# A change to a kernel

A Trainium2 kernel in raw Bass. Each change is traced through the code before it is run; then its result is given, and at the end why.

## The inputs

The reference program's inputs, by name, type and shape:

~~~text
x: float32 [3125, 128]
src: int32 [103125]
dst: int32 [103125]
edge_attr_64: float32 [103125, 64]
L0_gnn_W1: float32 [128, 128]
L0_gnn_b1: float32 [128]
L0_gnn_W2: float32 [128, 128]
L0_gnn_b2: float32 [128]
L1_gnn_W_in: float32 [128, 128]
L1_gnn_b_in: float32 [128]
L1_gnn_W_out: float32 [128, 128]
L1_gnn_b_out: float32 [128]
L1_gnn_w_ih: float32 [384, 256]
L1_gnn_w_hh: float32 [384, 128]
L1_gnn_b_ih: float32 [384]
L1_gnn_b_hh: float32 [384]
L2_gnn_u: float32 [64, 64]
L2_gnn_w1: float32 [256, 256]
L2_gnn_b1: float32 [256]
L2_gnn_w2: float32 [256, 256]
L2_gnn_b2: float32 [256]
L2_gnn_w3: float32 [256, 128]
L2_gnn_b3: float32 [128]
L3_gnn_Ws0: float32 [128, 256]
L3_gnn_Wn0: float32 [128, 256]
L3_gnn_b0: float32 [256]
L3_gnn_Ws1: float32 [256, 128]
L3_gnn_Wn1: float32 [256, 128]
L3_gnn_b1: float32 [128]
~~~

## The kernel

This version passes the check below. Parts that the changes do not touch are left out, as marked.

~~~python
from contextlib import ExitStack
import concourse.bass as bass
from concourse import mybir
F32 = mybir.dt.float32
F32R = mybir.dt.float32r
BF16 = mybir.dt.bfloat16
FP16 = mybir.dt.float16
U8 = mybir.dt.uint8
I32 = mybir.dt.int32
ALU = mybir.AluOpType
ACT = mybir.ActivationFunctionType
AX = mybir.AxisListType
N = 3125
E = 103125
D = 128
DE = 64
LO, HI = 125, 25
# ... lines 18 to 25 left out
QL = 126
# ... lines 27 to 42 left out
CH = 392
NC = 8
NP = CH * NC
# ... lines 46 to 57 left out
FLAG_FROM = 13
# ... lines 59 to 63 left out
def gnn_program(nc, x, src, dst, edge_attr, p, out):
    with ExitStack() as ctx:
# ... lines 66 to 71 left out
        xT = sb("xT", [D, NP], F32)
        eaT = sb("eaT", [D, NP], F32)
        rowb = sb("rowb", [D, NP], F32)
        wa = sb("wa", [D, HI * D], F32)
        wb = sb("wb", [D, HI * D], F32)
# ... lines 77 to 87 left out
        mean_w = sb("mean_w", [D, 1], F32)
        cols = sb("cols", [D, 32], F32)
# ... lines 90 to 105 left out
        bank = [ctx.enter_context(nc.psum_tensor(f"bank{i}", [128, 512], F32)) for i in range(8)]
# ... lines 107 to 110 left out
        before = free[:, 0:GP * NS * 2].bitcast(BF16).rearrange("p (g b) -> p g b", g=GP)
# ... lines 112 to 160 left out
        one_bf = wb[:, 6 * TE * DE:6 * TE * DE + 1].bitcast(BF16)[:, 0:1]
        upper = [a[:, :].bitcast(BF16).rearrange("p (w h) -> p w h", h=2) for a in oh_dst_row]
        ea_in = [a[:, r * TE * DE:(r + 1) * TE * DE].rearrange("p (j f) -> p j f", j=TE)
                 for a, n in ((wb, 6), (rowb[:, 2 * nd:], RE - 6)) for r in range(n)]
        w_order = [f"wih{i}" for i in range(6)] + [f"whh{i}" for i in range(3)]
        wt = {n: wl1[:, (i + 3) * D:(i + 4) * D] for i, n in enumerate(w_order)}
        gate_w = wl1[:, 3 * D:9 * D]
        gate_pairs = gate_w.rearrange("p (g k n) -> p g k n", g=3, k=2)
        wt["L0_gnn_W1"], wt["L0_gnn_W2"] = wl3[:, 0:D], wl3[:, D:2 * D]
# ... lines 170 to 176 left out
        ws1 = wl3[:, 512:768].rearrange("p (k n) -> p k n", k=2)
        wn1 = wl3[:, 768:1024].rearrange("p (k n) -> p k n", k=2)
        def late(h, a, n):
            return counts_all[:, h, RAW_AT + 4 * a:RAW_AT + 4 * (a + n)].bitcast(F32)
        bias_w = late(22, 0, 2 * D).rearrange("p (k n) -> p k n", k=2)
        BIAS_AT, PARTS = 96, 3
        bias_rows = slice(BIAS_AT, BIAS_AT + 2 * PARTS)
        bias_f = eaT[bias_rows, 0:3 * D]
        bias_part = wb[bias_rows, 14 * D:17 * D].bitcast(BF16)[:, 0:3 * D]
        bias_bf = wl1[bias_rows, 0:3 * D].bitcast(BF16)[:, 0:3 * D]
        has_edges = eaT[bias_rows, :].bitcast(BF16)[:, 0:NP]
        edge_rows = eaT[bias_rows, :].bitcast(BF16)[:, NP:2 * NP]
        raw_ih = counts_all[:, 19:22, RAW_AT:RAW_AT + 8 * D].bitcast(F32)
        raw_hh = counts_all[:, 19:22, RAW_AT + 8 * D:RAW_AT + 12 * D].bitcast(F32)
        raw = [late(18, 0, D), late(18, D, D)] + [late(19 + w // 2, w % 2 * D, D) for w in range(6)] + [late(19 + g, 2 * D, D) for g in range(3)]
        C_B1, C_B2, C_BIH, C_BHH, C_L2B1, C_L2B2, C_L2B3, C_L3B0, C_L3B1, C_U, C_L2BU = \
            0, 1, 2, 5, 8, 10, 12, 13, 15, 16, 17
        C_BR, C_BZ, C_EPS = 19, 20, 21
        C_BN, C_BF, FOLD_AT = 28, 29, 400
        C_BIN, C_BOUT, C_MIN, C_MOUT, C_MID, C_LOW = 22, 23, 24, 25, 26, 27
# ... lines 197 to 202 left out
        g_bad = small[:, 6:7]
# ... lines 204 to 206 left out
        g_flag_lists = small[0:1, 4:5].bitcast(I32)
# ... lines 208 to 243 left out
        def chunk(c):
            return slice(c * CH, (c + 1) * CH) if isinstance(c, int) else bass.ds(c * CH, CH)
# ... lines 246 to 323 left out
        def wait_back_all(eng, i, k=NGR - 1):
            for b in {k, max(k - 1, 0)}:
                wait_back(eng, i, b)
# ... lines 327 to 352 left out
        def flag_of_odd(eng):
            eng.wait_ge(s["flag_odd"], 2)
            return eng.value_load(g_flag_odd, min_val=0, max_val=1)
# ... lines 356 to 358 left out
        def flag_of_lists(eng):
            eng.wait_ge(s["flag_lists"], 2)
            return eng.value_load(g_flag_lists, min_val=0, max_val=1)
        def general_sources(pool, k, taken, after):
            source, target = GENERAL[k]
            with pool.If(taken):
# ... lines 365 to 373 left out
                else:
# ... lines 375 to 381 left out
                    nc.gpsimd.nop().then_inc(g_sem(k, "table_made"), 1)
                pool.wait_ge(g_sem(k, "table_made"), 2 * turn(k) + 2)
                with pool.Fori(0, EPP) as j:
# ... lines 385 to 389 left out
                    elif source != "ones":
                        pool.dma_start(g_idx, source.rearrange("(p e) -> p e", p=LO)[:, bass.ds(j, 1)]).then_inc(g_loaded[k], 16)
                        pool.wait_ge(g_loaded[k], j * 32 + 32)
                        pool.nop().then_inc(s["g_idx_seen"], 1)
# ... lines 394 to 416 left out
        def general_products(pe, k, taken, after, again=None):
# ... lines 418 to 446 left out
        def _(sp):
# ... lines 448 to 461 left out
            for e in range(NE):
# ... lines 463 to 473 left out
                if e >= X_FROM and (e - X_FROM) % X_EVERY == 0 and (e - X_FROM) // X_EVERY <= PAIRS:
                    h = (e - X_FROM) // X_EVERY * 2
                    a, n = h * LO, min(2, HI - h)
                    sp.dma_start(wa[:LO, h * D:(h + n) * D], x[a:a + n * LO, :].rearrange("(p r) f -> p (r f)", r=n)).then_inc(s["x_in"], 16)
            deg_row = deg_d.rearrange("(a n) -> a n", a=1)
            sent = SENT * 2 * LO
            sp.wait_ge(s["ea_kept"], -(-sent // (EW * EB)))
            sp.dma_start(deg_row[:, 0:sent], eaT[DE:DE + 1, 0:sent]).then_inc(s["deg_out"], 16)
# ... lines 482 to 486 left out
            with sp.If(flag_of_lists(sp)):
                sp.wait_ge(s["a_kept"], 1)
                sp.dma_start(deg_d.rearrange("(a n) -> a n", a=1), eaT[DE:DE + 1, :]).then_inc(s["deg_again"], 16)
                sp.wait_ge(s["deg_again"], 16)
                degrees_to_tiles(s["deg_again"])
            sp.wait_ge(s["fold_kept"], 3)
            sp.wait_ge(s["bias_split"], 4)
            sp.dma_start(gate_w_d, gate_w).then_inc(s["ws_out"], 16)
            sp.dma_start(eaT[DE:2 * DE, :], eaT[0:DE, :]).then_inc(s["ea_twice"], 16)
# ... lines 496 to 501 left out
            sp.wait_ge(s["gates_done"], 4 * NC - 2)
            sp.dma_start(l2w2, p["L2_gnn_w2"].rearrange("(k p) n -> p k n", k=2)).then_inc(s["l2w_in"], 16)
            with sp.If(flag_of_odd(sp)):
                sp.wait_ge(s["gates_done"], 4 * NC)
                sp.dma_start(eaT[DE:2 * DE, :], eaT[0:DE, :]).then_inc(s["ea_twice"], 16)
# ... lines 507 to 516 left out
            with sp.If(flag_of(sp)):
                sp.wait_ge(s["g_redo"], R_NODES + 8)
                for k, (g, n) in enumerate(GROUPS):
                    sp.dma_start(rows_of_out(k), wb[:LO, g * D:(g + n) * D]).then_inc(s["out_again"], 16)
                sp.wait_ge(s["out_again"], 16 * NGR)
        @block.gpsimd
        def _(pool):
# ... lines 524 to 532 left out
            nc.gpsimd.memset(mean_w[:, :], 1.0 / D).then_inc(s["const_made"], 1)
            nc.gpsimd.memset(cols[:, C_EPS:C_EPS + 1], EPS).then_inc(s["const_made"], 1)
            nc.gpsimd.memset(g_bad, 0.0)
            nc.gpsimd.memset(ones_bf, 1.0).then_inc(s["const_made"], 1)
            nc.gpsimd.memset(eaT[:, N:NP], 0.0).then_inc(s["pad_made"], 1)
# ... lines 538 to 556 left out
            for q in range(NQ):
                pool.wait_ge(s["idx_made"], q + 1)
                for k, ids in enumerate((dst, src)):
                    nc.gpsimd.indirect_dma_start(lists_i[:, (2 * q + k) * SLOTS:(2 * q + k + 1) * SLOTS], None, ids.rearrange("(e a) -> e a", a=1),
                                                 bass.IndirectOffsetOnAxis(list_idx[:QL, q:q + 1], 0)).then_inc(list_in[q], 16)
# ... lines 562 to 581 left out
        def _(act):
# ... lines 583 to 601 left out
            act.dma_start(wt["L0_gnn_W2"], p["L0_gnn_W2"]).then_inc(s["w_in"], 16)
            act.wait_ge(s["const_made"], 7)
            nc.scalar.activation(small[:, 10:11], mean_w[:, :], ACT.Copy)
            def keep_lists(q):
# ... lines 606 to 608 left out
                nc.scalar.activation(lo_list[:, a:b, :], turned[0].rearrange("p j c -> p c j")[:, 0:QL, :], ACT.Copy).then_inc(s["list_kept"], 1)
# ... lines 610 to 628 left out
            def keep_edges(g):
                ne = len(edge_blocks(g))
                act.wait_ge(s["apart_made"], g + 1)
                nc.scalar.activation(eaT[0:DE + 1, EB * g * EW:(EB * g + ne) * EW], bank[5 + g % 2][0:DE + 1, FOLDED_AT:FOLDED_AT + ne * EW], ACT.Copy).then_inc(s["ea_kept"], 1)
            xn = wa[:LO, :].rearrange("p (h f) -> p h f", h=HI)
            def keep_x(i):
                g, n = GROUPS[i]
                act.wait_ge(s["xt_made"], i + 1)
                nc.scalar.activation(at_nodes(xT[:, g * LO:(g + n) * LO], n), by_node(bank[7][:, 0:n * LO], n), ACT.Copy).then_inc(s["xt_kept"], 1)
# ... lines 638 to 641 left out
            def keep_fold(i):
                if i < 3:
# ... lines 644 to 646 left out
                    if i == 2:
                        nc.scalar.activation(cols[:, C_BF:C_BF + 3], bank[7][:, FOLD_AT:FOLD_AT + 3], ACT.Copy).then_inc(s["fold_kept"], 1)
# ... lines 649 to 651 left out
                if i == 3:
                    nc.scalar.activation(bias_f, bank[7][bias_rows, 0:3 * D], ACT.Copy).then_inc(s["bias_kept"], 1)
                else:
                    g, n = ((0, 4), (4, 2))[i - 4]
                    nc.scalar.activation(wl1[:, (3 + g) * D:(3 + g + n) * D], bank[7][:, 0:n * D], ACT.Copy).then_inc(s["fold_kept"], 1)
# ... lines 657 to 695 left out
            def widen_set(q, pair, h, u):
# ... lines 697 to 699 left out
                nc.scalar.activation(set_buffer(u, m), counts[:, SETS[u][0]:sum(SETS[u]), chunk(c)], ACT.Copy).then_inc(s["set_a_ready"], 1)
# ... lines 701 to 712 left out
            def deviations(i, part):
                n = n_place(i, part)
                act.wait_ge(s["norm_var"], parts_until(i, part))
                nc.scalar.activation(n["sd"], n["var"], ACT.Sqrt, bias=cols[:LO, C_EPS:C_EPS + 1], scale=1.0 / D).then_inc(s["norm_sd"], 1)
# ... lines 717 to 727 left out
            def keep_back(i, k):
                g, n = GROUPS[k]
                act.wait_ge(s["norm_back"], NGR * i + k + 1)
                nc.scalar.activation(at_nodes(xT[:, g * LO:(g + n) * LO], n), by_node(bank[BACK_BANK[i][k]][:, 0:n * LO], n), ACT.Copy).then_inc(s["xt_a"], 1)
# ... lines 732 to 746 left out
            def hidden_state(c, done):
                nc.scalar.activation(wa[:, chunk(c)], wb[:, chunk(c)], ACT.Relu, bias=cols[:, C_B1:C_B1 + 1]).then_inc(s[done], 1)
            for c in range(1, NC):
                widen_set(0, c // 2, c % 2, 1)
                act.wait_ge(s["sum_kept"], c)
# ... lines 752 to 762 left out
            act.wait_ge(s["sum_kept"], NC)
# ... lines 764 to 778 left out
            with act.If(taken):
                act.wait_ge(s["g_redo"], R_TILES + 4)
                nc.scalar.activation(n_whole("sd")[:, 0:20], n_whole("var")[:, 0:20], ACT.Sqrt, bias=cols[:LO, C_EPS:C_EPS + 1], scale=1.0 / D).then_inc(s["g_redo"], 1)
# ... lines 782 to 802 left out
            for c in range(NC):
                act.wait_ge(s["gates_done"], 4 * c + 1)
                if c >= 2:
                    act.wait_ge(s["gate_y"], c - 1)
                nc.scalar.activation(gate_place(c, 0), bank[0][:, 0:CH], ACT.Sigmoid, bias=cols[:, C_BR:C_BR + 1]).then_inc(s["gate_r"], 1)
                act.wait_ge(s["gates_done"], 4 * c + 2)
                nc.scalar.activation(gate_place(c, 1), bank[1][:, 0:CH], ACT.Sigmoid, bias=cols[:, C_BZ:C_BZ + 1], scale=-1.0).then_inc(s["gate_z"], 1)
# ... lines 810 to 814 left out
                nc.scalar.activation(gate_place(c, 3), gate_place(c, 2), ACT.Tanh, bias=cols[:, C_BN:C_BN + 1]).then_inc(s["gate_n"], 1)
# ... lines 816 to 881 left out
            with act.If(taken):
                act.wait_ge(s["g_redo"], R_NODES + 4)
                nc.scalar.activation(n_whole("sd"), n_whole("var"), ACT.Sqrt, bias=cols[:LO, C_EPS:C_EPS + 1], scale=1.0 / D).then_inc(s["g_redo"], 1)
        @block.vector
        def _(dve):
# ... lines 887 to 890 left out
            nc.vector.tensor_scalar(last_dst, g_last, 0.5, 1.0 / BW, ALU.add, ALU.mult).then_inc(s["dve_w"], 1)
            dve.wait_ge(s["dve_w"], landed.next())
            def compare(q0, q1):
                for g in range(GP):
                    nc.vector.tensor_scalar(before[:, g, q0:q1], block_no[:, q0:q1], last_dst[:, g:g + 1], None, ALU.is_gt).then_inc(s["before_made"], 1)
            def list_starts(q):
                b, at_q = (0, 0) if q == 0 else (1, Q_AT[q] - QL)
                nc.vector.scalar_tensor_tensor(picked[:, q * QL:(q + 1) * QL], bank[b][:QL, at_q:at_q + QL], float(GE), ident[:QL, :QL],
                                               ALU.mult, ALU.mult, accum_out=first_edge[:, q:q + 1]).then_inc(s["dve_w"], 1)
                dve.wait_ge(s["dve_w"], landed.next())
                nc.vector.tensor_scalar(list_idx[:QL, q:q + 1], first_edge[:, q:q + 1], float(E - SLOTS), None, ALU.min).then_inc(s["idx_made"], 1)
            def edge_starts(b):
# ... lines 903 to 905 left out
                nc.vector.tensor_scalar(starts_f[:, e0:e1], bank[b][0:1, first:q1 - q0:BW], float(GE), float(E - ECAP), ALU.mult, ALU.min).then_inc(s["dve_w"], 1)
# ... lines 907 to 910 left out
            def make_lists(q):
# ... lines 912 to 914 left out
                nc.vector.tensor_scalar(half_i, l_src, -0.5, 0.5, ALU.add, ALU.mult).then_inc(s["dve_w"], 1)
                nc.vector.tensor_scalar(hi_i, l_src, 0.5 - LO, 0.5 / LO, ALU.add, ALU.mult).then_inc(s["dve_w"], 1)
                nc.vector.tensor_scalar(dst_25, l_dst, float(HI), key_base[:QL, q:q + 1], ALU.mult, ALU.add).then_inc(s["dve_w"], 1)
# ... lines 918 to 921 left out
                nc.vector.scalar_tensor_tensor(dst_25, hi_i, 2.0, dst_25, ALU.mult, ALU.add).then_inc(s["dve_w"], 1)
# ... lines 923 to 927 left out
                nc.vector.scalar_tensor_tensor(src_odd, half_i, -2.0, l_src, ALU.mult, ALU.add).then_inc(s["dve_w"], 1)
                nc.vector.scalar_tensor_tensor(list_bf[:, q % 2, 0, :], hi_i, -float(LO), half_i, ALU.mult, ALU.add).then_inc(s["list_made"], 1)
# ... lines 930 to 938 left out
            nc.vector.tensor_tensor(unsorted, dst_i, dst_next, ALU.is_gt).then_inc(s["dve_w"], 1)
            dve.wait_ge(s["dve_w"], landed.n + 1)
            nc.vector.tensor_reduce(g_bad[:LO, :], unsorted, AX.X, ALU.max).then_inc(s["dve_w"], 1)
# ... lines 942 to 951 left out
            nc.vector.scalar_tensor_tensor(spans[:, 1:NE + 1], ends_f[:, 1:NE + 1], float(GE), starts_f[:, 0:NE], ALU.mult, ALU.subtract).then_inc(s["dve_w"], 1)
# ... lines 953 to 958 left out
            nc.vector.scalar_tensor_tensor(g_bad[0:1, :], g_most[0:1, :], float(ECAP), g_bad[0:1, :], ALU.is_gt, ALU.max).then_inc(s["dve_w"], 1)
            landed.next()
            for g in range(NGP):
                r, n = g % 2, blocks_of(g)
                b0 = g * GB
                dve.wait_ge(s["list_kept"], 2 * min((b0 + n - 1) // QL, NQ - 1) + 2)
# ... lines 965 to 983 left out
                if g == NQ:
                    nc.vector.tensor_tensor(crowded[:QL, :], lists_i.rearrange("p (q s) -> p q s", q=NQ)[:, :, SLOTS - 1], past_block[:QL, :],
                                            ALU.is_lt).then_inc(s["dve_w"], 1)
                    dve.wait_ge(s["dve_w"], landed.next())
                    nc.vector.scalar_tensor_tensor(crowded[:QL, :], list_idx[:QL, :], float(E - SLOTS), crowded[:QL, :], ALU.is_ge, ALU.is_lt).then_inc(s["dve_w"], 1)
                    dve.wait_ge(s["dve_w"], landed.next())
                    nc.vector.tensor_tensor(past_two[:QL, :], lists_i.rearrange("p (q s) -> p q s", q=NQ)[:, :, D], past_two[:QL, :],
                                            ALU.is_lt).then_inc(s["dve_w"], 1)
                    dve.wait_ge(s["dve_w"], landed.next())
                    nc.vector.tensor_tensor(crowded[:QL, :], crowded[:QL, :], past_two[:QL, :], ALU.max).then_inc(s["dve_w"], 1)
                    dve.wait_ge(s["dve_w"], landed.next())
# ... lines 995 to 1001 stand in the diff
                ne = len(es)
                dve.wait_ge(dst_ready[g % 3], 16 * sum(len(edge_blocks(i)) for i in range(g % 3, g + 1, 3)))
                if g >= 2:
                    dve.wait_ge(s["ea_made"], EB * (g - 1))
                r0 = es[0] % RD
                nc.vector.scalar_tensor_tensor(oh_dst[r][:, 0:ne * TE, :],
                                               dst_e[:, r0:r0 + ne, :].rearrange("p e (j a) -> p (e j) a", a=1).to_broadcast([128, ne * TE, EW]), -float(EB * g * EW),
# ... lines 1009 to 1014 left out
            nc.vector.memset(xT[:, N:NP], 0.0).then_inc(s["pads_made"], 1)
# ... lines 1016 to 1019 left out
            general_one_hots(dve, 0, bad_lists, lambda c: nc.vector.tensor_copy(eaT[0:DE + 1, chunk(c)], bank[c][0:DE + 1, 0:CH]))
# ... lines 1021 to 1028 left out
            nc.vector.tensor_scalar(g_most[:LO, :], g_most[:LO, :], 120.0, None, ALU.is_gt).then_inc(s["dve_w"], 1)
            landed.next()
            dve.wait_ge(s["dve_w"], landed.next())
            nc.vector.tensor_tensor(g_any[:QL, :], g_most[:QL, :], g_bad[:QL, :], ALU.max).then_inc(s["flag_part"], 1)
            dve.wait_ge(s["sqrt_made"], 1)
            nc.vector.tensor_tensor(dis_col[:, :], dis_col[:, :], dis_tmp[:, :], ALU.mult).then_inc(s["dve_w"], 1)
# ... lines 1035 to 1037 left out
            def scaled_nodes(*groups):
                for g, n in [GROUPS[k] for k in groups]:
                    nc.vector.tensor_tensor(xn[:, g:g + n, :], xn[:, g:g + n, :],
                                            dis_col[:, g:g + n].rearrange("p (h a) -> p h a", a=1).to_broadcast([LO, n, D]),
                                            ALU.mult).then_inc(s["nodes_made"], 1)
            def low_nodes(*groups):
                for i in groups:
                    g, n = GROUPS[i]
                    dve.wait_ge(s["f_hi_made"], i + 1)
                    nc.vector.tensor_tensor(f_lo[:, g:g + n, :], xn[:, g:g + n, :], f_hi[:, g:g + n, :].bitcast(F32),
                                            ALU.subtract).then_inc(s["f_lo_made"], 1)
            scaled_nodes(0)
            dve.wait_ge(s["flag_made"], 1)
            nc.vector.tensor_scalar(g_flag, bank[3][0:1, 0:1], 0.0, None, ALU.is_gt).then_inc(s["flag_made"], 1)
            scaled_nodes(1)
            def conv(q, pair, off, u):
                m = off * 3 + u // 2
                dve.wait_ge(s["set_d_used"], pair * 6 + (24 * q + m + 1))
                nc.vector.tensor_copy(set_buffer(u, m), counts[:, SETS[u][0]:sum(SETS[u]), chunk(pair * 2 + off)]).then_inc(s["set_d_ready"], 1)
# ... lines 1057 to 1061 left out
            nc.vector.tensor_tensor(dis_rest, dis_col[:, :], dis_part[:, 0, :], ALU.subtract).then_inc(s["dis_split"], 1)
# ... lines 1063 to 1065 left out
            nc.vector.tensor_tensor(dis_part[:, 2, :], dis_rest, dis_part[:, 1, :], ALU.subtract).then_inc(s["dis_split"], 1)
# ... lines 1067 to 1070 left out
            scaled_nodes(2, 3)
            low_nodes(2)
            conv(0, 0, 0, 2)
            low_nodes(3)
            scaled_nodes(4)
# ... lines 1076 to 1082 stand in the diff
                nc.vector.tensor_reduce(cols[:, C_MID:C_MID + 1], ident[:, BIAS_AT:BIAS_AT + 2 * PARTS].rearrange("p (k n) -> p k n", k=2)[:, :, 1:3], AX.XY, ALU.add)
# ... lines 1084 to 1095 stand in the diff
                    if squared:
                        nc.vector.tensor_tensor(rowb[:, chunk(c)], rowb[:, chunk(c)], rowb[:, chunk(c)], ALU.mult).then_inc(s["rowb_sq"], 1)
                        dve.wait_ge(s["rowb_sq"], c + 1)
                    dve.wait_ge(s["set_d_used"], pair * 6 + (24 * q + 3 * off + 3 + 2))
                    kept = dest(c) if callable(dest) else dest[:, chunk(c)]
                    nc.vector.tensor_tensor(kept, bank[off][:, 0:CH], rowb[:, chunk(c)], ALU.mult).then_inc(s["sum_kept"], 1)
                def body(pair, last):
                    for h in range(2):
                        if first_last or h or not isinstance(pair, int) or pair:
                            conv(q, pair, h, 4)
                        ahead = not (last and h == 1)
                        if ahead:
                            conv(q, pair, h + 1, 0)
                        elif then is not None:
                            conv(then, 0, 0, 0)
                        if early is not None:
                            early(pair * 2 + h)
                        keep(pair, h)
                        if ahead:
                            conv(q, pair, h + 1, 2)
                        if more is not None:
                            dve.wait_ge(s["sum_kept"], pair * 2 + (NC * q + h + 1))
# ... lines 1118 to 1125 left out
            def lower_halves(i, groups=range(NGR)):
                for k in groups:
                    g, n = GROUPS[k]
                    dve.wait_ge(s["f_hi_made"], i * NGR + k + 1)
                    nc.vector.tensor_tensor(f_lo[:, g:g + n, :], bank[4 + k % 4][:LO, 0:n * D].rearrange("p (h f) -> p h f", h=n),
                                            f_hi[:, g:g + n, :].bitcast(F32), ALU.subtract).then_inc(s["f_lo_made"], 1)
# ... lines 1132 to 1140 left out
            def variances(i, part):
# ... lines 1142 to 1148 left out
                nc.vector.tensor_tensor(n["gap"], n["gap"], n["gap"], ALU.mult).then_inc(s["dve_w"], 1)
                dve.wait_ge(s["dve_w"], landed.next())
                nc.vector.scalar_tensor_tensor(n["var"], n["gap"], D / 4.0, n["var"], ALU.mult, ALU.add).then_inc(s["norm_var"], 1)
            def scales(i, part):
# ... lines 1153 to 1156 left out
                nc.vector.scalar_tensor_tensor(n["shift"], n["sum"], -0.5, n["scale"], ALU.mult, ALU.mult).then_inc(s["norm_scale"], 1)
# ... lines 1158 to 1168 left out
            def keep_back(i, k):
                g, n = GROUPS[k]
                dve.wait_ge(s["norm_back"], NGR * i + k + 1)
                nc.vector.tensor_copy(at_nodes(xT[:, g * LO:(g + n) * LO], n), by_node(bank[BACK_BANK[i][k]][:, 0:n * LO], n)).then_inc(s["xt_d"], 1)
            def low_part(i, q, k):
                g, n = GROUPS[k]
                dve.wait_ge(s["f_hi_made"], q * NGR + k + 1)
                nc.vector.tensor_tensor(f_lo[:, g:g + n, :], z_group(i, k), f_hi[:, g:g + n, :].bitcast(F32), ALU.subtract).then_inc(s["f_lo_made"], 1)
# ... lines 1177 to 1203 left out
            def all_looked():
# ... lines 1205 to 1213 left out
                nc.vector.tensor_scalar(g_flag_odd, bank[2][0:1, 0:1], 0.0, None, ALU.is_gt).then_inc(s["flag_odd"], 1)
# ... lines 1215 to 1218 left out
            def state_times_factor(c, kept, done):
                dve.wait_ge(s[kept], c + 1)
                nc.vector.tensor_tensor(wa[:, chunk(c)], wa[:, chunk(c)], rowb[:, chunk(c)], ALU.mult).then_inc(s[done], 1)
            def states_again():
                nc.vector.tensor_copy(set_buffer(0, 0), counts[:, SETS[0][0]:sum(SETS[0]), chunk(0)])
                for c in range(NC - 1):
                    state_times_factor(c, "fm_again", "fm_again_f")
            def early_states(c):
                look(0, c)
# ... lines 1228 to 1235 stand in the diff
                    state_times_factor(c - 1, "fm_kept", "fm_more")
            flags = []
            neighbour_sum(0, wb, then=1, unrolled=True, early=early_states)
            taken = flags[0]
            dve.wait_ge(s["sum_kept"], NC)
            sum_times_factor(1, wb, states_again)
# ... lines 1242 to 1246 left out
            def with_input(c):
                return nc.vector.scalar_tensor_tensor(wa[:, chunk(c)], wb[:, chunk(c)], cols[:, C_B2:C_B2 + 1], xT[:, chunk(c)], ALU.add, ALU.add)
            def general_with_input(c):
                nc.vector.tensor_tensor(wb[:, chunk(c)], bank[c][:, 0:CH], rowb[:, chunk(c)], ALU.mult).then_inc(s["g_redo"], 1)
# ... lines 1251 to 1267 left out
            def input_added(c):
                nc.vector.scalar_tensor_tensor(wa[:, chunk(c)], tmp[:, 2, :], cols[:, C_B2:C_B2 + 1], xT[:, chunk(c)], ALU.add, ALU.add).then_inc(s["y_made"], 1)
            neighbour_sum(1, lambda c: tmp[:, 2, :], input_added, 2, unrolled=True, early=first_norm)
            general_one_hots(dve, 2, taken, general_with_input)
            with dve.If(taken):
                nc.vector.tensor_copy(set_buffer(0, 0), counts[:, SETS[0][0]:sum(SETS[0]), chunk(0)]).then_inc(s["g_redo"], 1)
# ... lines 1274 to 1287 left out
                nc.vector.tensor_tensor(gap, gap, gap, ALU.mult).then_inc(s["g_redo"], 1)
                dve.wait_ge(s["g_redo"], R_TILES + 3)
                nc.vector.scalar_tensor_tensor(var, gap, D / 4.0, var, ALU.mult, ALU.add).then_inc(s["g_redo"], 1)
# ... lines 1291 to 1293 left out
                nc.vector.scalar_tensor_tensor(shift, total, -0.5, scale, ALU.mult, ALU.mult).then_inc(s["g_redo"], 1)
# ... lines 1295 to 1321 left out
            dve.wait_ge(s["fold_kept"], 3)
            nc.vector.tensor_tensor(cols[:, C_BR:C_BZ + 1], cols[:, C_BIH:C_BIH + 2], cols[:, C_BHH:C_BHH + 2], ALU.add).then_inc(s["dve_w"], 1)
            nc.vector.tensor_tensor(cols[:, C_BN:C_BN + 1], cols[:, C_BIH + 2:C_BIH + 3], cols[:, C_BF + 2:C_BF + 3], ALU.add)
            dve.wait_ge(s["dve_w"], landed.next())
            nc.vector.tensor_tensor(cols[:, C_BR:C_BZ + 1], cols[:, C_BR:C_BZ + 1], cols[:, C_BF:C_BF + 2], ALU.add).then_inc(s["dve_w"], 1)
            dve.wait_ge(s["dve_w"], landed.next())
            nc.vector.tensor_scalar(cols[:, C_BZ:C_BZ + 1], cols[:, C_BZ:C_BZ + 1], -1.0, None, ALU.mult).then_inc(s["dve_w"], 1)
# ... lines 1329 to 1331 left out
            odd_kind = flag_of_odd(dve)
            general_one_hots(dve, 4, odd_kind, lambda c: nc.vector.tensor_copy(wb[:, chunk(c)], bank[c][:, 0:CH]))
            with dve.If(odd_kind):
                dve.wait_ge(s["ea_twice"], 16)
                nc.vector.tensor_scalar(edge_rows, rowb[bias_rows, :], cols[bias_rows, C_MIN:C_MIN + 1], None, ALU.mult).then_inc(s["odd_w"], 1)
                dve.wait_ge(s["odd_w"], 1)
                nc.vector.scalar_tensor_tensor(edge_rows, wb[bias_rows, 0:NP], cols[bias_rows, C_MOUT:C_MOUT + 1], edge_rows, ALU.mult, ALU.add).then_inc(s["odd_w"], 1)
                dve.wait_ge(s["odd_w"], 2)
                nc.vector.tensor_scalar(wb[:, 0:NP], wb[:, 0:NP], 1.0, None, ALU.max).then_inc(s["odd_w"], 1)
                dve.wait_ge(s["odd_w"], 3)
                nc.vector.reciprocal(wb[:, 0:NP], wb[:, 0:NP]).then_inc(s["odd_w"], 1)
# ... lines 1343 to 1345 left out
                nc.vector.tensor_tensor(cols[:, C_BR:C_BZ + 1], cols[:, C_BIH:C_BIH + 2], cols[:, C_BHH:C_BHH + 2], ALU.add).then_inc(s["odd_w"], 1)
                dve.wait_ge(s["odd_w"], 5)
                nc.vector.tensor_scalar(cols[:, C_BZ:C_BZ + 1], cols[:, C_BZ:C_BZ + 1], -1.0, None, ALU.mult).then_inc(s["odd_w"], 1)
# ... lines 1349 to 1351 left out
            for c in range(NC):
                dve.wait_ge(s["gates_done"], 4 * c + 3)
                dve.wait_ge(s["gate_r"], c + 1)
                nc.vector.scalar_tensor_tensor(gate_place(c, 2), bank[3][:, 0:CH], cols[:, C_BHH + 2:C_BHH + 3], gate_place(c, 0), ALU.add, ALU.mult).then_inc(s["gate_h"], 1)
                if c == 6:
                    scales(1, 0)
                dve.wait_ge(s["gates_done"], 4 * c + 4)
# ... lines 1359 to 1362 left out
                if c == 5:
                    variances(1, 0)
                    dve.wait_ge(s["l2_bias"], 1)
                    nc.vector.tensor_tensor(cols[:, C_L2BU:C_L2BU + 2], cols[:, C_L2B1:C_L2B1 + 2], bank[7][:, 0:2], ALU.add).then_inc(s["bu_made"], 1)
# ... lines 1367 to 1372 left out
                nc.vector.tensor_tensor(gate_place(c, 0), gate_place(c, 3), xT[:, chunk(c)], ALU.subtract).then_inc(s["dve_w"], 1)
                dve.wait_ge(s["dve_w"], landed.next())
                nc.vector.tensor_tensor(gate_place(c, 0), gate_place(c, 0), gate_place(c, 1), ALU.mult).then_inc(s["dve_w"], 1)
                dve.wait_ge(s["dve_w"], landed.next())
                nc.vector.scalar_tensor_tensor(wa[:, chunk(c)], xT[:, chunk(c)], 2.0, gate_place(c, 0), ALU.mult, ALU.add).then_inc(s["gate_y"], 1)
# ... lines 1378 to 1441 left out
            def general_with_state(c):
                nc.vector.tensor_tensor(wa[:, chunk(c)], bank[c][:, 0:CH], rowb[:, chunk(c)], ALU.mult).then_inc(s["g_redo"], 1)
# ... lines 1444 to 1460 left out
            def result(c):
                nc.vector.tensor_tensor(wa[:, chunk(c)], wa[:, chunk(c)], tmp[:, 1 + c % 2, :], ALU.add).then_inc(s["y_made"], 1)
# ... lines 1463 to 1469 left out
            with dve.If(taken):
                for c in range(NC):
                    dve.wait_ge(s["g_redo"], R_SUMS + NC)
                    nc.vector.scalar_tensor_tensor(wa[:, chunk(c)], bank[c][:, 0:CH], cols[:, C_L3B1:C_L3B1 + 1], wa[:, chunk(c)], ALU.add, ALU.add).then_inc(s["g_redo"], 1)
# ... lines 1474 to 1485 left out
                nc.vector.tensor_tensor(n_whole("gap"), n_whole("gap"), n_whole("gap"), ALU.mult).then_inc(s["g_redo"], 1)
                dve.wait_ge(s["g_redo"], R_NODES + 3)
                nc.vector.scalar_tensor_tensor(n_whole("var"), n_whole("gap"), D / 4.0, n_whole("var"), ALU.mult, ALU.add).then_inc(s["g_redo"], 1)
# ... lines 1489 to 1491 left out
                nc.vector.scalar_tensor_tensor(n_whole("shift"), n_whole("sum"), -0.5, n_whole("scale"), ALU.mult, ALU.mult).then_inc(s["g_redo"], 1)
# ... lines 1493 to 1499 left out
        def _(pe):
            mm = nc.tensor.matmul
            pe.nop().then_inc(s["set_d_used"], 2)
            pe.nop().then_inc(s["set_a_used"], 1)
            pe.wait_ge(s["const_made"], 7)
            for b, (q0, q1) in enumerate(INDEX_BANKS):
                for g in range(GP):
                    pe.wait_ge(s["before_made"], GP * b + g + 1)
                    last = mm(bank[b][:, 0:q1 - q0], ones_bf[:LO, :].to_broadcast([LO, D]), before[:, g, q0:q1], start=g == 0, stop=g == GP - 1)
                last.then_inc(s["before_summed"], 1)
            def transpose_lists(q):
# ... lines 1511 to 1513 left out
                for k in range(2):
                    pe.wait_ge(s["list_made"], 2 * q + k + 1)
                    for j in range(2):
                        last = nc.tensor.transpose(flat[:, (2 * k + j) * 128:(2 * k + j) * 128 + QL], list_bf[:, q % 2, k, j * 128:(j + 1) * 128],
                                                   ident_bf[:QL, :QL])
                    last.then_inc(s["list_t"], 1)
            def fold_quads(g):
                pe.wait_ge(s["apart_kept"], g + 1)
                for k in range(len(edge_blocks(g))):
                    last = mm(bank[5 + g % 2][0:DE + 1, FOLDED_AT + k * EW:FOLDED_AT + (k + 1) * EW], apart[:, g % 2, k, :], fold[:, 0:EW], start=True, stop=True)
                last.then_inc(s["apart_made"], 1)
            xn = wa[:LO, :].rearrange("p (h f) -> p h f", h=HI)
            def x_turned(i):
                g, n = GROUPS[i]
                if i == 0:
                    pe.wait_ge(s["x_in"], 16 * (PAIRS + 1))
                    pe.wait_ge(s["fold_kept"], 3)
                else:
                    pe.wait_ge(s["xw_kept"], i)
                for h in range(n):
                    last = nc.tensor.transpose(bank[7][:, h * LO:(h + 1) * LO], xn[:, g + h, :], ident[:LO, :LO])
                last.then_inc(s["xt_made"], 1)
            def x_times_w(i):
                g, n = GROUPS[i]
                if i == 0:
                    pe.wait_ge(s["w_in"], 14 * 16)
                pe.wait_ge(s["xt_kept"], i + 1)
                for h in range(n):
                    last = mm(bank[7][:LO, h * D:(h + 1) * D], xT[:, tile_nodes(g + h)], wt["L0_gnn_W1"], start=True, stop=True)
                last.then_inc(s["xw_made"], 1)
            def fold_step(i):
# ... lines 1545 to 1547 left out
                elif i < 4:
                    pe.wait_ge(s["raw_kept"], i)
                    if i == 3:
                        pe.wait_ge(s["fold_kept"], 1)
                        pe.wait_ge(s["bias_w_made"], 1)
                else:
                    pe.wait_ge(s["bias_kept"], 1)
                    pe.wait_ge(s["fold_kept"], i - 3)
# ... lines 1556 to 1574 left out
            for g in range(NGP):
# ... lines 1576 to 1578 left out
                for u, (ug, i, n) in enumerate(UNITS):
# ... lines 1580 to 1583 left out
                    for b in range(n):
                        keys = oh_key[r][:, (i + b) // 2, :, :, (i + b) % 2].rearrange("p m k -> p (m k)")
                        mm(bank[u % UB][:, b * BK:(b + 1) * BK], oh_lo[r][:, i + b, :, 0], keys[:, 0:BK], start=True, stop=False)
                        if g == NGP - 1:
                            mm(bank[u % UB][:, b * BK:b * BK + 2 * HI], oh_lo[r][:, i + b, :, 1],
                               oh_last[:, (i + b) // 2, :, :, (i + b) % 2].rearrange("p m k -> p (m k)"), start=False, stop=False)
                        last = mm(bank[u % UB][:, b * BK + 2 * HI:(b + 1) * BK], oh_lo[r][:, i + b, :, 1], keys[:, BK:NK * HI], start=False, stop=True)
# ... lines 1591 to 1594 left out
                if g >= 2:
                    pe.wait_ge(s["ea_kept"], g - 1)
                pe.wait_ge(ea_ready[r], 16 * edges_of_side(g))
                for k, e in enumerate(edge_blocks(g)):
                    for j in range(TE):
                        quad = 32 * (j % 4)
                        at = (k * TE + j) * EW
                        mm(bank[5 + r][quad:quad + 32, k * (DE + 1):k * (DE + 1) + DE], oh_dst_row[r][:, at:at + 32], ea_in[e % RE][:, j, :], start=(j < 4), stop=(j >= 4))
                    for j in range(TE):
                        quad = 32 * (j % 4)
                        at = (k * TE + j) * EW
                        last = mm(bank[5 + r][quad:quad + 32, k * (DE + 1) + DE:(k + 1) * (DE + 1)], upper[r][:, at:at + 32, 1], one_bf, start=(j < 4), stop=(j >= 4))
                    last.then_inc(s["ea_made"], 1)
                if g:
                    fold_quads(g - 1)
                if 0 <= g - FOLD_FROM < FOLD_STEPS:
                    fold_step(g - FOLD_FROM)
                if g == FLAG_FROM:
# ... lines 1613 to 1619 stand in the diff
            fold_quads(NGP - 1)
            pe.wait_ge(s["ea_kept"], NGP)
            for h in range(2 * SENT, HI):
                last = mm(bank[7][:LO, h:h + 1], eaT[DE:DE + 1, tile_nodes(h)], ident[DE:DE + 1, DE:DE + 1], start=True, stop=True)
            last.then_inc(s["deg_turned"], 1)
            pe.wait_ge(s["unit_kept"], NU)
            pe.nop().then_inc(s["g_used"], 1)
            pe.nop().then_inc(s["o_used"], 1)
            pe.nop().then_inc(s["a_used"], 1)
            general_products(pe, 0, bad_lists, [("xt_kept", NGR)])
            pe.wait_ge(s["flag_part"], 2)
            mm(bank[3][0:1, 0:1], g_any[:QL, :], mean_w[:QL, 0:1], start=True, stop=True).then_inc(s["flag_made"], 1)
# ... lines 1632 to 1673 left out
            def wait_bank(q, t, h):
                v = NC * q + h - 1
                if v >= 0:
                    pe.wait_ge(s["sum_kept"], t * 2 + v)
                elif t:
                    pe.wait_ge(s["sum_kept"], t * 2 + v)
# ... lines 1680 to 1747 left out
            general_products(pe, 1, taken, [("sum_kept", NC), ("fm_more", NC - 1)], tiles_again)
# ... lines 1749 to 1759 left out
            general_products(pe, 2, taken, [("sum_kept", 2 * NC), ("norm_scale", 2), ("norm_za", scaled_count(0, 3))])
# ... lines 1761 to 1773 left out
                    back_group(0, c - 1)
            for c in range(NC):
                if c == NC - 1:
                    pe.wait_ge(s["odd_made"], 1)
# ... lines 1778 to 1793 stand in the diff
                        pe.wait_ge(s["gate_r"], c)
                    input_gates(c, 0, two_sums)
                    if c:
                        pe.wait_ge(s["gate_z"], c)
                    else:
                        pe.wait_ge(s["sum_kept"], 3 * NC)
# ... lines 1800 to 1806 stand in the diff
                    if c in (2, 3, 4):
                        node_group(1, c - 2, "gate_y", chunks_for[c - 2])
                    if c == 4:
                        pe.wait_ge(s["l2w_in"], 80)
                        for m in range(2):
                            last = mm(bank[7][:, m:m + 1], l2w1u[:, m * D:(m + 1) * D], cols[0:DE, C_U:C_U + 1], start=True, stop=True)
                        last.then_inc(s["l2_bias"], 1)
                    if c == NC - 1:
                        back_group(1, 0)
                        node_group(1, 3, "gate_y", chunks_for[3])
                        back_group(1, 1)
            def inputs_there():
# ... lines 1819 to 1830 stand in the diff
                inputs_there()
                gates(False)
            def hidden1(c):
                if c >= 1:
                    pe.wait_ge(s["l2_b1"], c)
                wait_back(pe, 1, ((c + 1) * CH - 1) // (4 * LO))
                for m in range(2):
                    mm(bank[m][:, 0:CH], l2w1x[:, m * D:(m + 1) * D], xT[:, chunk(c)], start=True, stop=False)
                if c == 0:
                    pe.wait_ge(s["ea_twice"], 16)
                mm(bank[0][:, 0:CH], l2w1a[:, 0:D], eaT[0:DE, chunk(c)], start=False, stop=True)
                mm(bank[1][:, 0:CH], l2w1b, eaT[DE:2 * DE, chunk(c)], start=False, stop=True).then_inc(s["l2_h1"], 1)
            def hidden2(c):
# ... lines 1844 to 1848 left out
                for m in range(2):
                    for k in range(2):
                        last = mm(bank[2 + m][:, 0:CH], l2w2[:, k, m * D:(m + 1) * D], l2_hidden(0, c, k), start=(k == 0), stop=(k == 1))
# ... lines 1852 to 1896 left out
            for c in range(NC):
                pe.wait_ge(s["sum_kept"], 4 * NC)
# ... lines 1899 to 1954 left out
~~~

## The check

Each version is built for the chip and then run in the instruction-level simulator with its race detector on. The run must end, and the outputs must be finite and agree with the reference within bounds. A version can fail by a data race, a semaphore race, a deadlock, NaN or inf, wrong values, a read of memory that it has not written, or a refusal by the build. The simulator fills memory that was never written with NaN and refuses most reads of bytes that still belong to an earlier tile.

## Change 1, to the kernel above

~~~diff
--- before.py
+++ after.py
@@ -995,7 +995,7 @@
                     nc.vector.tensor_reduce(g_most[:QL, :], crowded[:QL, :], AX.X, ALU.max).then_inc(s["dve_w"], 1)
                     dve.wait_ge(s["dve_w"], landed.next())
                     nc.vector.tensor_tensor(g_bad[:QL, :], g_bad[:QL, :], g_most[:QL, :], ALU.max).then_inc(s["flag_part"], 1)
-                if g == FLAG_FROM + 1:
+                if g == FLAG_FROM + 3:
                     dve.wait_ge(s["flag_lists"], 1)
                     nc.vector.tensor_scalar(g_flag_lists, bank[5][0:1, 400:401], 0.0, None, ALU.is_gt).then_inc(s["flag_lists"], 1)
                 es = edge_blocks(g)
@@ -1076,7 +1076,7 @@
             low_nodes(4)
             scaled_nodes(5, 6)
             low_nodes(5, 6)
-            def bias_parts():
+            def bias_masks():
                 dve.wait_ge(s["const_made"], 7)
                 for m, a in ((C_MIN, BIAS_AT), (C_MOUT, BIAS_AT + PARTS)):
                     nc.vector.tensor_reduce(cols[:, m:m + 1], ident[:, a:a + PARTS], AX.X, ALU.add)
@@ -1084,12 +1084,13 @@
                 nc.vector.tensor_reduce(cols[:, C_LOW:C_LOW + 1], ident[:, BIAS_AT + 2:BIAS_AT + 2 * PARTS:PARTS], AX.X, ALU.add).then_inc(s["masks_made"], 1)
                 dve.wait_ge(s["bias_kept"], 1)
                 dve.wait_ge(s["masks_made"], 1)
-                mid, low = cols[bias_rows, C_MID:C_MID + 1], cols[bias_rows, C_LOW:C_LOW + 1]
-                for m in (mid, low):
-                    nc.vector.tensor_copy(bias_part, bias_f).then_inc(s["bias_split"], 1)
-                    dve.wait_ge(s["bias_split"], 1 if m is mid else 3)
-                    nc.vector.scalar_tensor_tensor(bias_f if m is mid else bias_bf, bias_part, m, bias_f, ALU.mult, ALU.subtract).then_inc(s["bias_split"], 1)
-                    dve.wait_ge(s["bias_split"], 2 if m is mid else 4)
+            def bias_part_taken(k):
+                m = cols[bias_rows, (C_MID, C_LOW)[k]:(C_MID, C_LOW)[k] + 1]
+                dve.wait_ge(s["bias_split"], 2 * k)
+                nc.vector.tensor_copy(bias_part, bias_f).then_inc(s["bias_split"], 1)
+                dve.wait_ge(s["bias_split"], 2 * k + 1)
+                nc.vector.scalar_tensor_tensor((bias_f, bias_bf)[k], bias_part, m, bias_f, ALU.mult, ALU.subtract).then_inc(s["bias_split"], 1)
+                dve.wait_ge(s["bias_split"], 2 * k + 2)
             def neighbour_sum(q, dest, more=None, then=None, unrolled=False, first_last=True, squared=False, early=None):
                 def keep(pair, off):
                     c = pair * 2 + off
@@ -1228,8 +1229,10 @@
                 if c == 0:
                     dve.wait_ge(s["row_kept"], NGR)
                     dve.wait_ge(s["pads_made"], 2)
-                if c == 1:
-                    bias_parts()
+                if c == 4:
+                    bias_masks()
+                if c in (5, 6):
+                    bias_part_taken(c - 5)
                 if c == 3:
                     flags.append(flag_of(dve))
                 if c:
@@ -1613,7 +1616,7 @@
                     pe.wait_ge(s["flag_part"], 1)
                     pe.wait_ge(s["ea_kept"], g)
                     mm(bank[5][0:1, 400:401], g_bad[:QL, :], mean_w[:QL, 0:1], start=True, stop=True).then_inc(s["flag_lists"], 1)
-                if g == FLAG_FROM + 2:
+                if g == FLAG_FROM + 5:
                     bad_lists = flag_of_lists(pe)
                 if 0 <= g - X_STEPS < 2 * NGR:
                     (x_turned, x_times_w)[(g - X_STEPS) % 2]((g - X_STEPS) // 2)
@@ -1778,16 +1781,21 @@
                     mm(bank[2][0:1, 0:1], g_odd[:LO, :], mean_w[:LO, 0:1], start=True, stop=True).then_inc(s["flag_odd"], 1)
                 sum_chunk(2, c // 2, c % 2, back_in_sum, looking=True)
             general_products(pe, 3, taken, [("sum_kept", 3 * NC), ("xt_a", 4), ("xt_d", 3)])
-            odd_kind = flag_of_odd(pe)
             def input_gates(c, g, two_sums):
-                last = mm(bank[g][:, 0:CH], wt[f"wih{2 * g}"], wa[:, chunk(c)], start=True, stop=not two_sums and g == 2)
+                ahead = c == 0 and g == 0
+                last = mm(bank[g][:, 0:CH], wt[f"wih{2 * g}"], wa[:, chunk(c)], start=not ahead, stop=not two_sums and (g == 2 or ahead))
                 if two_sums:
                     mm(bank[g][:, 0:CH], wt[f"wih{2 * g + 1}"], wb[:, chunk(c)], start=False, stop=False)
-                if g < 2:
+                if g < 2 and not ahead:
                     last = mm(bank[g][:, 0:CH], wt[f"whh{g}"], xT[:, chunk(c)], start=False, stop=not two_sums)
                 if two_sums:
                     last = mm(bank[g][:, 0:CH], bias_bf[:, g * D:(g + 1) * D], has_edges[:, chunk(c)], start=False, stop=True)
                 last.then_inc(s["gates_done"], 1)
+            def first_own_products():
+                wait_back_all(pe, 0)
+                pe.wait_ge(s["sum_kept"], 3 * NC - 1)
+                mm(bank[3][:, 0:CH], wt["whh2"], xT[:, chunk(0)], start=True, stop=True)
+                mm(bank[0][:, 0:CH], wt["whh0"], xT[:, chunk(0)], start=True, stop=False)
             def gates(two_sums):
                 for c in range(NC):
                     if c:
@@ -1800,7 +1808,10 @@
                     input_gates(c, 1, two_sums)
                     if c:
                         pe.wait_ge(s["gate_h"], c)
-                    mm(bank[3][:, 0:CH], wt["whh2"], xT[:, chunk(c)], start=True, stop=True).then_inc(s["gates_done"], 1)
+                    if c:
+                        mm(bank[3][:, 0:CH], wt["whh2"], xT[:, chunk(c)], start=True, stop=True).then_inc(s["gates_done"], 1)
+                    else:
+                        pe.nop().then_inc(s["gates_done"], 1)
                     if c:
                         pe.wait_ge(s["gate_t"], c)
                     input_gates(c, 2, two_sums)
@@ -1819,12 +1830,15 @@
                 pe.wait_ge(s["ws_made"], 1)
                 pe.wait_ge(s["sum_kept"], 3 * NC - 1)
                 wait_back_all(pe, 0)
+            first_own_products()
+            odd_kind = flag_of_odd(pe)
             with pe.If(odd_kind):
                 inputs_there()
                 pe.wait_ge(s["sum_kept"], 3 * NC)
                 for k in ODD:
                     general_products(pe, k, None, [])
                 pe.wait_ge(s["ws_again"], 16)
+                first_own_products()
                 gates(True)
                 pe.wait_ge(s["ea_twice"], 32)
             with pe.Else():
~~~

### Trace

1. The hunks, in order.
- H1: the DVE read of `bank[5][0:1, 400:401]` into `g_flag_lists` moves from g = 14 to g = 16; semaphore `flag_lists`.
- H2, H3: `bias_parts` splits into `bias_masks` and `bias_part_taken(k)`; `cols`, `bias_part` (in `wb`), `bias_f` (in `eaT`), `bias_bf` (in `wl1`), `bias_split`.
- H4: those calls move from c == 1 to c == 4, 5, 6 of `early_states`.
- H5: the PE's `flag_of_lists` moves from g = 15 to g = 18.
- H6: `flag_of_odd(pe)` moves down; `input_gates` treats c = 0, g = 0 as already started; `first_own_products` writes `bank[3]` and `bank[0]`.
- H7: for c = 0 the `bank[3]` matmul becomes `pe.nop().then_inc(s["gates_done"], 1)`.
- H8: `first_own_products()` runs before the `If` and again inside it.

2. H1 and H5, counts. The PE matmul at g == 13 raises `flag_lists` to 1. DVE waits for 1, reads and raises it to 2. `flag_of_lists` waits for 2. DVE at g = 16 waits on `ea_made` for blocks up to group 14, and the PE blocks on the flag only at the end of g = 18. No cycle forms. `NGP` and `edge_blocks` are left out, so whether g = 16 and 18 exist cannot be read off.

3. H1, is the `bank[5]` read still kept apart from PE writes? The PE writes `bank[5 + r]` in the edge matmuls and `bank[5 + g % 2]` in `fold_quads(g - 1)`. The PE's `r` is set in omitted lines. `fold_quads` and `keep_edges` use `g % 2` for the same group, so `r = g % 2` is taken. `bank[5]` is then written by the edge matmuls of even g and by `fold_quads` of even groups, which is issued in the following odd trip.
- Before the change, the flag matmul closes PE trip 13, and DVE reads in its trip 14 before it builds `oh_dst[r]` for group 14. The PE's next `bank[5]` writes are the group 14 edge matmuls, which consume `oh_dst_row[r]`. The read sits between the flag matmul and that producer, so the bank is quiet.
- After the change, DVE builds `oh_dst` for groups 14 and 15 first. The PE runs the group 14 edge matmuls into `bank[5]` partitions 0 to 127, the group 15 matmuls into `bank[6]`, and then `fold_quads(14)` into `bank[5][0:65, ...]`.

4. What has DVE waited for when it reads in trip 16? The read stands above `es = edge_blocks(g)`. The last printed wait on the PE edge work is trip 15's `dve.wait_ge(s["ea_made"], EB * (g - 1))`, which is `EB * 14`, meaning groups 0 to 13. The wait for `EB * 15` (group 14 done) comes below the read. `flag_lists >= 1` orders only the work of PE trip 13 and earlier. Lines 965 to 983 and 1009 to 1014 are left out. A wait there on unit consumption or on `apart` could place the group 14 edge matmuls ahead of the read.

5. `fold_quads(14)` is not covered in the same way. It is issued in PE trip 15 after the group 15 edge matmuls, which raise `ea_made` to `EB * 16`. DVE first waits for `EB * 16` in trip 17, below that trip's flag position. The printed wait in front of the fold is `pe.wait_ge(s["apart_kept"], g + 1)` = 15, and the engine and trip that raise `apart_kept` are left out. If DVE raises it after the read, the fold is ordered. No printed line says so, and the group 14 edge matmuls must precede that copy anyway. On the printed lines, neither write is ordered against the read. Both touch bank 5, quadrant 0. The Trainium skill, "PSUM — Partial Sum Buffer", states that two engines on one bank and quadrant collide even at different columns. The value at column 400 survives a `start=True`, which clears bits and not data. Whether `FOLDED_AT + k * EW` reaches column 400 is left out. Finding: an unordered PE write and DVE read of `bank[5]`.

6. H2 to H4, `bias_split`. For k = 0 the waits are 0, 1, 2 around increments to 1 and 2. For k = 1 they are 2, 3, 4. The SP's wait for 4 is still met, at c = 6. The masks are written at c = 4 under `masks_made` before c = 5 reads them.

7. H4, does the later `bias_part` meet live `wb` data? It spans 384 bf16 values, which is f32 columns 1792 to 1983 of partitions 96 to 101.
- Chunk 4 is columns 1568 to 1959 and chunk 5 is 1960 to 2351.
- `early(c)` runs before `keep` of chunk c, which writes `wb[:, chunk(c)]` for q = 0.
- At c = 1 the scratch was used before chunks 4 and 5 were written.
- At c = 5, `keep` of chunk 4 has already written columns 1568 to 1959, and `tensor_copy(bias_part, bias_f)` overwrites columns 1792 to 1959 of it on six partitions.
- ACT's `hidden_state` reads `wb[:, chunk(c - 1)]` after `act.wait_ge(s["sum_kept"], c)`. No printed wait in `bias_part_taken` orders the copy against that read or against the `keep` write (`sum_kept` 5).
- At c = 6 the copy overwrites columns 1960 to 1983 of chunk 5, just written by `keep`.

This is a second race, and it carries corrupted sums with it. It rests on printed lines only.

8. H6 and H8, `bank[0]`. `first_own_products` opens the group with `whh0` (`start=True`). `input_gates(0, 0)` adds `wih0` with `start=False`, and stops there or after the bias matmul. No other `start=True` lands in `bank[0]` in between on the Else path. The If path reopens the group after `general_products`. `sum_kept >= 3 * NC - 1` = 23 covers chunk 6 of q = 2, the last reader of `bank[0]`. `wt["whh0"]` lies at block 9 of `wl1`, outside `gate_w` (blocks 3 to 8). Some of the earlier readers of `bank[3]` are left out.

9. H7. The nop raises `gates_done` to 3 for c = 0, and DVE then reads `bank[3]`. The same skill page states that a nop increment fires once earlier instructions are dispatched, not completed. It can therefore overtake the increments 1 and 2 of the two `input_gates` matmuls. ACT's wait for `4 * c + 1` could be met by the nop, and `act.wait_ge(s["gates_done"], 4 * c + 2)` by matmul 1 plus the nop while `bank[1]` is in flight. The `pe.wait_ge(s["sum_kept"], 24)` stands before the second matmul but waits for neither matmul, so both counts are exposed. This is a possible semaphore race, late in the run.

10. Ranking. The `bank[5]` read at trip 16 comes first in time. It is a PSUM bank conflict unless omitted waits bracket it on both sides. The `bias_part` overlap comes next, and it is an unordered write against ACT's read on every schedule. The nop on `gates_done` is met last. The first two faults are both data races, so the forecast is a data race reported before the gates are reached.

Verdict before the run: it fails with a data race (chance of passing: 6 in 100).

### Result

The version failed with a data race.

~~~text
PsumBankConflict: PSUM bank conflict (core 0): DVE READ(bank5) and the earlier PE WRITE(bank5) both use PSUM bank 5, partitions 0-31, and nothing orders them: the earlier instruction is PE instruction #1663 and engine DVE is only synchronized with PE instructions through #1646.
Prior Instruction I-7370 :  PE Matmult out=[dt.float32@bank5_set+65:[[512, 32], [1, 64]]] in=[dt.float32@wb_set+512:[[3200, 128], [1, 64]], dt.float32@rowb_set+200:[[3136, 128], [1, 32]]] start_tensor_calc=True stop_tensor_calc=False tile_size=(128, 32) tile_position=(0, 0) 
Current Instruction I-3648 : DVE TensorScalarPtr wait:S[flag_lists]>=1 out=[dt.int32@small_set+4:[[16, 1], [1, 1]]] in=[dt.float32@bank5_set+400:[[512, 1], [1, 1]], 0] op0=AluOpType.is_gt reverse0=False op1=AluOpType.bypass reverse1=False apply_transpose=False is_tensor_scalar_addr=False is_scalar_tensor_tensor=False is_tensor_tensor_scan=False negate_second_output=False  update:S[flag_lists]++1
~~~

## Trying a fix

Steps 3 and 4 found it: I-3648 is H1's read at `bank5_set+400`; I-7370, PE #1663, is an edge matmul, beyond #1646. Restoring trip 14 orders both writes behind the read. Steps 7 and 9 add scratch before chunk 4 and a wait before the nop.

~~~diff
--- before.py
+++ after.py
@@ -996,5 +996,5 @@
                     dve.wait_ge(s["dve_w"], landed.next())
                     nc.vector.tensor_tensor(g_bad[:QL, :], g_bad[:QL, :], g_most[:QL, :], ALU.max).then_inc(s["flag_part"], 1)
-                if g == FLAG_FROM + 3:
+                if g == FLAG_FROM + 1:
                     dve.wait_ge(s["flag_lists"], 1)
                     nc.vector.tensor_scalar(g_flag_lists, bank[5][0:1, 400:401], 0.0, None, ALU.is_gt).then_inc(s["flag_lists"], 1)
@@ -1230,8 +1230,8 @@
                     dve.wait_ge(s["row_kept"], NGR)
                     dve.wait_ge(s["pads_made"], 2)
-                if c == 4:
+                if c == 2:
                     bias_masks()
-                if c in (5, 6):
-                    bias_part_taken(c - 5)
+                if c in (3, 4):
+                    bias_part_taken(c - 3)
                 if c == 3:
                     flags.append(flag_of(dve))
@@ -1812,4 +1812,5 @@
                         mm(bank[3][:, 0:CH], wt["whh2"], xT[:, chunk(c)], start=True, stop=True).then_inc(s["gates_done"], 1)
                     else:
+                        pe.wait_ge(s["gates_done"], 2)
                         pe.nop().then_inc(s["gates_done"], 1)
                     if c:
~~~

The flag read again precedes the one-hots that group 14's matmuls need, while the PE's own flag load stays at trip 18. Both scratch uses end, with `bias_split` at 4, before chunk 4 is kept. The nop now follows the two counted matmuls, and `gates_done` totals are unchanged. What remains open is the early `bank[3]` product, some of whose earlier readers are not printed, and the accumulation opened before the branch; passing is likely. Chance of passing: 77 in 100.

The patched version passed the check.

The run confirms the three hunks together; none was tested alone, and the patched version was not run on a chip. The patch cures the bank conflict by taking back H1's later read. That group 14's matmuls wait for the one-hots rests on left-out lines. The scratch is used at c = 3 and 4, not 5 and 6, and the nop waits for both gate matmuls. Moving the flag matmul two trips later too might keep H1, untested.

## Why change 1 failed

The Trainium skill, "PSUM — Partial Sum Buffer", gives the rule: two engines on one bank and quadrant collide even at disjoint columns. In the original kernel the read stood ahead of the DVE write of group 14's `oh_dst[r]`, which that group's edge matmuls likely wait for in left-out lines. On a chip an overlap in time raises `PSUM_COLLISION` and can return a wrong flag (not run).

The trace in hindsight. The forecast was right. Steps 3 and 4 decided it. One claim is overstated: step 7 says it rests on printed lines only, and step 10 says it holds on every schedule, but the call of `hidden_state` and the body of `look`, which runs first in `early_states`, are left out. The overlap of columns itself is printed.

Step 3 inferred `r = g % 2` from the printed lines of `fold_quads` and `keep_edges`; the PE's own line is left out. Step 4 left open whether left-out waits place the edge matmuls ahead of the read; the message shows they do not. The message does not name step 5's `fold_quads(14)`, whose order against the read rests on the left-out `apart_kept` producer.

Step 7's overlap (columns 1792 to 1983 of `wb`) and step 9's nop were not run to a failure.

To carry over. When a PSUM read is moved, list every access by another engine to the same bank and quadrant that could now run beside it, whatever its columns. Each one needs a wait, or a chain of waits, that orders it before or after the read. A write ordered before the read must also leave the value that the read needs.
